# A change to a kernel

A Trainium2 kernel in Tile for eight cores. Each change is traced through the code before it is run; then its result is given, and at the end why.

## The kernel

This version passes the check below. Parts that the changes do not touch are left out, as marked.

~~~python
import numpy as np
from concourse import mybir
dt = mybir.dt
A = mybir.AluOpType
F = mybir.ActivationFunctionType
X = mybir.AxisListType
BF = dt.bfloat16
FP = dt.float32
def input_shard_spec():
    return {"L0_attn_x": (("core_a", "core_b", "hbm"), None, None)}
def _tables():
    p = np.arange(128)
    c32 = np.arange(32)
    cols = {}
    parts = []
    off = 0
    def add(name, a):
        nonlocal off
        a = np.asarray(a, np.float32).reshape(128, -1)
        cols[name] = (off, off + a.shape[1])
        parts.append(a)
        off += a.shape[1]
# ... lines 23 to 52 left out
    add("ex", np.tile(np.concatenate([tri, np.arange(1, 17)])[None], (128, 1)))
# ... lines 54 to 59 left out
def kernel(tc, ins, outs):
# ... lines 61 to 64 left out
    NB = bf_np.shape[1]
    tab_bf = nc.inline_tensor(bf_np.astype(ml_dtypes.bfloat16), name="tab_bf")
    V, S, G, T = nc.vector, nc.scalar, nc.gpsimd, nc.tensor
    import contextlib
    with contextlib.ExitStack() as es:
        cp = es.enter_context(tc.sbuf_pool(name="cp", bufs=1))
        wk = es.enter_context(tc.sbuf_pool(name="wk", bufs=2))
        w1p = es.enter_context(tc.sbuf_pool(name="w1p", bufs=1))
        pa = es.enter_context(tc.psum_pool(name="pa", bufs=4))
        pc = es.enter_context(tc.psum_pool(name="pc", bufs=2))
        pt = es.enter_context(tc.psum_pool(name="pt", bufs=2))
        def pbig(name="big"):
            return pa.tile([128, 512], FP, name=name, tag="big")
        def ptr(name="tr"):
            return pt.tile([128, 1024], BF, name=name, tag="tr")
        def perm(ap):
            return ap.rearrange("p (g h d) -> p g d h", g=4, h=4, d=8)
        NOS = mybir.DependencyInfo(mybir.DependencyClass.NoSync, mybir.DependencyReason.DATA)
        def after(x, y_):
            tc.add_manual_dep(x.ins, y_.ins.name, NOS, reason="table phase")
        pre = S.preload_act_table_set("natural_log_exp_and_others")
        VA = cp.tile([32, 32], BF, name="VA")
        VR = cp.tile([32, 128], BF, name="VR")
        G.memset(VA[:], 0.0)
        G.memset(VR[:], 0.0)
        cb = cp.tile([128, NB], BF, name="cb")
        xB = cp.tile([128, 8, 128], BF, name="xB")
# ... lines 92 to 98 left out
        def wload(name, rows, ncol, eng):
            k = rows // 128
            t = cp.tile([128, k, ncol], BF, name="ld_" + name)
            eng.dma_start(out=t[:], in_=ins[name][:, :].rearrange("(k p) f -> p k f", p=128))
            return t
        nc.sync.dma_start(out=xB[:, 4:8], in_=xsrc[:, 4:8])
        W0 = wload("L0_attn_W", 128, 128, nc.sync)
        nc.sync.dma_start(out=cb[:, c1:NB], in_=tab_bf[:, c1:NB])
        w1 = wload("L0_ffn_w1_w", 512, 128, nc.sync)
        w2 = wload("L0_ffn_w2_w", 512, 128, nc.sync)
        VROW = {}
        r = 0
        for s, n in (("L0_ffn_w1_s", 4), ("L0_ffn_w2_s", 4), ("L0_ffn_h1_s", 4), ("L0_ffn_h2_s", 4), ("L0_ffn_w3_s", 1),
                     ("L0_attn_o_norm_w", 1), ("L0_attn_o_norm_b", 1), ("L1_attn_bq", 1), ("L1_attn_bk", 1),
                     ("L1_attn_bv", 1), ("L1_attn_bo", 1), ("L1_ffn_b", 1)):
            G.dma_start(out=VR[r:r + n, :], in_=ins[s][:].rearrange("(k p) -> k p", p=128))
            VROW[s] = r
            r += n
        h1 = wload("L0_ffn_h1_w", 512, 512, nc.sync)
        h2 = wload("L0_ffn_h2_w", 512, 512, nc.sync)
        w3 = wload("L0_ffn_w3_w", 128, 512, nc.sync)
        Wq = wload("L1_attn_Wq", 128, 128, nc.sync)
        Wk = wload("L1_attn_Wk", 128, 128, nc.sync)
        Wv = wload("L1_attn_Wv", 128, 128, nc.sync)
        Wo = wload("L1_attn_Wo", 128, 128, nc.sync)
        LW = wload("L1_ffn_W", 128, 128, nc.sync)
        LV = wload("L1_ffn_V_r", 128, 32, nc.sync)
        LC = wload("L1_ffn_C", 128, 32, nc.sync)
        def c(name):
            a, b = cols[name]
            return cb[:, a:b]
        ident = c("ident")
        hmask = c("hmask")
        epsc = cp.tile([128, 2], FP, name="epsc")
        G.memset(epsc[:, 0:1], 1e-5)
        G.memset(epsc[:, 1:2], float(np.finfo(np.float32).eps) * 1e-5)
        rm = cp.tile([128, 4], FP, name="rm")
        V.tensor_copy(rm[:], c("rm"))
        eo = cp.tile([128, 2], FP, name="eo")
        V.tensor_copy(eo[:], c("eo"))
        tpa = ptr("pa0")
        T.transpose(tpa[0:32, 0:32], VA[:], ident[0:32, 0:32])
        VAT = cp.tile([32, 4], BF, name="VAT")
        V.tensor_copy(VAT[:], tpa[0:32, 0:4])
        MM = cp.tile([32, 2, 4], BF, name="MM")
        V.tensor_tensor(MM[:], VAT[:, 0:2].unsqueeze(2).to_broadcast([32, 2, 4]),
                        c("rm")[0:32].unsqueeze(1).to_broadcast([32, 2, 4]), A.mult)
        ppv = pbig("ppv")
        T.matmul(ppv[:, 0:4], c("ind")[0:32, :], VAT[:], start=True, stop=True)
        T.matmul(ppv[:, 4:12], c("indg")[0:32, :], MM[:].rearrange("p a b -> p (a b)"), start=True, stop=True)
        pv = cp.tile([128, 12], FP, name="pv")
        V.tensor_copy(pv[:], ppv[:, 0:12])
        kwc = pv[:, 3:4]
        lg = cp.tile([128, 5], FP, name="lg")
        et = cp.tile([128, 5], FP, name="et")
        def small_params():
# ... lines 155 to 160 left out
            lp = cp.tile([128, 5], FP, name="lp")
            V.tensor_scalar(lp[:], lg[:], 1.0, None, A.add)
            ll = cp.tile([128, 5], FP, name="ll")
# ... lines 164 to 166 left out
            lnl = cp.tile([128, 5], FP, name="lnl")
# ... lines 168 to 171 left out
            bp = cp.tile([128, 5], FP, name="bp")
# ... lines 173 to 177 left out
        ext = cp.tile([128, 136, 4], FP, name="ext")
        dtri = cp.tile([128, 120, 4], BF, name="dtri")
        lamb = cp.tile([128, 16, 4], BF, name="lamb")
        dm = cp.tile([128, 2, 4], BF, name="dm")
        dmf = cp.tile([128, 4], FP, name="dmf")
        lam16 = cp.tile([128, 1], FP, name="lam16")
        DG = cp.tile([128, 32], BF, name="DG")
        i32rep = cp.tile([128, 16, 32], BF, name="i32rep")
        resetr = cp.tile([128, 256], BF, name="resetr")
        lng = cp.tile([128, 1], FP, name="lng")
        ramp = cp.tile([128, 512], FP, name="ramp")
        Gq = cp.tile([128, 512], BF, name="Gq")
        def decay_tables():
            G.tensor_tensor(ext[:], c("ex").unsqueeze(2).to_broadcast([128, 136, 4]),
                            lnlam4.unsqueeze(1).to_broadcast([128, 136, 4]), A.mult)
            S.activation(ext[:], ext[:], F.Exp)
            G.tensor_copy(lamb[:], ext[:, 120:136])
            V.tensor_tensor(dtri[:], ext[:, 0:120], bp4.unsqueeze(1).to_broadcast([128, 120, 4]), A.mult)
            m15 = cp.tile([128, 1], FP, name="m15")
            G.tensor_copy(m15[:], c("m15"))
            S.activation(dmf[:], lnlam4, F.Exp, scale=m15[:])
            V.tensor_tensor(dmf[:], dmf[:], bp4, A.mult)
            for i in range(2):
                V.tensor_scalar(dm[:, i], dmf[:], eo[:, i:i + 1], None, A.mult)
            S.activation(lam16[:], lnlam_p, F.Exp, scale=16.0)
            V.tensor_scalar(DG[:], c("i32"), lam16[:], None, A.mult)
            V.tensor_scalar(lng[:], pv[:, 2:3], 1e-30, None, A.max)
            S.activation(lng[:], lng[:], F.Ln)
            return S.activation(Gq[:], ramp[:], F.Exp, scale=lng[:])
        def const_tables():
            G.iota(ramp[:], pattern=[[1, 512]], base=0, channel_multiplier=0, allow_small_or_imprecise_dtypes=True)
            G.tensor_copy(i32rep[:], c("i32").unsqueeze(1).to_broadcast([128, 16, 32]))
            G.tensor_copy(resetr[:].rearrange("p (f n) -> p f n", n=8),
                          c("reset").unsqueeze(1).to_broadcast([128, 32, 8]))
        xT = cp.tile([128, 2, 512], BF, name="xT")
        xnT = cp.tile([128, 2, 512], BF, name="xnT")
        kT = cp.tile([128, 2, 512], BF, name="kT")
        fT = cp.tile([128, 2, 512], BF, name="fT")
        kG = cp.tile([128, 2, 16, 32], BF, name="kG")
        phase = {"ln": pre}
        def rstd(psum, eps_i, name):
            n = psum.shape[-1]
            r = wk.tile([128, n], FP, name=name + "l")
            i_ln = S.activation(r[:], psum, F.Ln, bias=epsc[:, eps_i:eps_i + 1])
            if phase["ln"] is not None:
                after(i_ln, phase["ln"])
            r2 = wk.tile([128, n], BF, name=name + "r")
            last = S.activation(r2[:], r[:], F.Exp, scale=-0.5)
            return r2, last
        def layernorm(src_bf, dst, nm, cen):
            n = src_bf.shape[-1]
            pp_ = pbig(nm + "c")
            ps = pp_[:, 0:n]
            T.matmul(ps, c(cen), src_bf, start=True, stop=True)
            sq = wk.tile([128, n], BF, name="sqh")
            S.activation(sq[:], ps, F.Square)
            pq_ = pbig(nm + "v")
            pv_ = pq_[:, 0:n]
            T.matmul(pv_, c("ones"), sq[:], start=True, stop=True)
            r, _ = rstd(pv_, 0, "lnh")
            V.tensor_tensor(dst, ps, r[:], A.mult)
        def front(b):
            tp = ptr("xtr")
            for k in range(4):
                T.transpose(tp[:, 128 * k:128 * k + 128], xB[:, 4 * b + k, :], ident)
            if b:
                S.activation(xT[:, b], tp[:, 0:512], F.Copy)
            else:
                V.tensor_copy(xT[:, b], tp[:, 0:512])
            ps = pbig("c0")
            T.matmul(ps[:], c("cen"), xT[:, b], start=True, stop=True)
            pcp = pbig("cP")
            T.matmul(pcp[:], c("cenP"), xT[:, b], start=True, stop=True)
            sq = wk.tile([128, 512], BF, name="sq")
            S.activation(sq[:], ps[:], F.Square)
            p2 = pbig("kss")
            T.matmul(p2[:], c("hm8"), sq[:], start=True, stop=False)
            T.matmul(p2[:], c("epsn"), sq[:], start=False, stop=True)
            pv_ = pbig("v0")
            T.matmul(pv_[:], c("ones"), sq[:], start=True, stop=True)
            rr, _ = rstd(p2[:], 1, "kr")
            V.scalar_tensor_tensor(kT[:, b], pcp[:], kwc, rr[:], A.mult, A.mult)
            r0, last = rstd(pv_[:], 0, "ln")
            V.tensor_tensor(xnT[:, b], ps[:], r0[:], A.mult)
            return last
        def front2(b):
            sq2 = wk.tile([128, 512], BF, name="sq")
            S.activation(sq2[:], kT[:, b], F.Square)
            p3 = pbig("kss2")
            T.matmul(p3[:], c("hm"), sq2[:], start=True, stop=True)
            S.activation(fT[:, b], p3[:], F.Identity, scale=bp_p, bias=1.0)
        def wtrans(dst_ap, blocks):
            n = len(blocks)
            for i0 in range(0, n, 8):
                bl = blocks[i0:i0 + 8]
                tp = ptr("wtr")
                for i, a in enumerate(bl):
                    T.transpose(tp[:, 128 * i:128 * i + 128], a, ident)
                S.activation(dst_ap[:, 128 * i0:128 * (i0 + len(bl))], tp[:, 0:128 * len(bl)], F.Copy)
        def wtrans_perm(dst, src, permcol=True):
            tp = ptr("wtr")
            T.transpose(tp[:, 0:128], src, ident)
            if permcol:
                V.tensor_copy(dst.rearrange("p (g d h) -> p g d h", g=4, d=8, h=4), perm(tp[:, 0:128]))
            else:
                V.tensor_copy(dst, tp[:, 0:128])
        WT = cp.tile([128, 128], BF, name="WT")
        wtrans_perm(WT[:], W0[:, 0, :])
        pvn = cp.tile([128, 32], FP, name="pvn")
        pvb = cp.tile([128, 32], BF, name="pvb")
        pvp = cp.tile([128, 2], FP, name="pvp")
        bias0 = cp.tile([128, 384], BF, name="bias0")
        one5 = cp.tile([32, 512], BF, name="one5")
        VOB = cp.tile([32, 128], BF, name="VOB")
        w12T = cp.tile([128, 1024], BF, name="w12T")
        h1T = cp.tile([128, 4, 512], BF, name="h1T")
        h2T = cp.tile([128, 4, 512], BF, name="h2T")
        w3T = cp.tile([128, 512], BF, name="w3T")
        w3s = cp.tile([128, 512], BF, name="w3s")
        def pcol(n, k=0):
            return pvn[:, VROW[n] + k:VROW[n] + k + 1]
        def vec_params():
            tpv = ptr("pvr")
            T.transpose(tpv[:, 0:32], VR[:], ident[0:32, 0:32])
            V.tensor_copy(pvn[:], tpv[:, 0:32])
            G.tensor_copy(pvb[:], pvn[:])
            pq2 = pbig("bqk")
            rb = VROW["L1_attn_bq"]
            T.matmul(pq2[:, 0:2], c("pmT"), pvb[:, rb:rb + 2], start=True, stop=True)
            V.tensor_copy(pvp[:], pq2[:, 0:2])
            pb = pbig("bias0")
            def sel(n):
                return ident[0:32, VROW[n]:VROW[n] + 1].to_broadcast([32, 128])
            b0kv = pb[:, 0:256].rearrange("p (g w f) -> p g w f", g=4, w=2)
            for i, n in enumerate(("L1_attn_bk", "L1_attn_bv")):
                for g in range(4):
                    T.matmul(b0kv[:, g, i], sel(n),
                             VR[:, 32 * g:32 * g + 32].rearrange("p (h d) -> p d h", h=4), start=True, stop=True)
            T.matmul(pb[:, 256:384], sel("L1_attn_bo"), VR[:], start=True, stop=False)
            T.matmul(pb[:, 256:384], sel("L1_ffn_b"), VR[:], start=False, stop=True)
            V.tensor_copy(bias0[:], pb[:, 0:384])
            G.memset(one5[:], 1.0)
            ro = VROW["L0_attn_o_norm_b"]
            rof = cp.tile([32, 1], FP, name="rof")
            G.tensor_copy(rof[:], ident[0:32, ro:ro + 1])
            G.tensor_scalar(VOB[:], VR[:], rof[:], None, A.mult)
        def ffn_weights():
            wtrans(w12T[:], [w1[:, k, :] for k in range(4)] + [w2[:, k, :] for k in range(4)])
            G.tensor_scalar(w3s[:], w3[:, 0, :], pcol("L0_ffn_w3_s"), None, A.mult)
        def ffn_weights2():
            for hT, h in ((h1T, h1), (h2T, h2)):
                for i in (0, 2):
                    wtrans(hT[:, i:i + 2].rearrange("p a b -> p (a b)"),
                           [h[:, o, 128 * (i + j):128 * (i + j) + 128] for j in range(2) for o in range(4)])
            wtrans(w3T[:], [w3s[:, 128 * k:128 * k + 128] for k in range(4)])
        Xt = cp.tile([128, 2, 16, 2, 32], BF, name="Xt")
        def solve(b):
            kg = wk.tile([128, 16, 32], BF, name="kg")
            V.transpose(kg[:], kT[:, b].rearrange("p (c t) -> p t c", t=16))
            tpk = ptr("kGt")
            for n in range(16):
                for g in range(4):
                    gs = slice(32 * g, 32 * g + 32)
                    T.transpose(tpk[gs, 32 * n:32 * n + 32], kT[gs, b, 32 * n:32 * n + 32], c("i32")[gs, :])
            ps = pbig("s")
            for t in range(16):
                for g in range(4):
                    T.matmul(ps[32 * g:32 * g + 32, 32 * t:32 * t + 32],
                             xnT[:, b].rearrange("p (c t) -> p t c", t=16)[:, t, :],
                             WT[:, 32 * g:32 * g + 32], start=True, stop=True)
            S.activation(Xt[:, b, :, 0, :], ps[:].rearrange("p (t f) -> p t f", t=16), F.Copy)
            S.activation(kG[:, b].rearrange("p a b -> p (a b)"), tpk[:, 0:512], F.Copy)
            G.tensor_tensor(Xt[:, b, :, 1, :].rearrange("p t (d h) -> p t d h", h=4),
                            kg[:].rearrange("p t (d h) -> p t d h", h=4),
                            lamb[:].unsqueeze(2).to_broadcast([128, 16, 8, 4]), A.mult)
            pr = w1p.tile([128, 120, 32], BF, name="pr")
            o = 0
            for j in range(15):
                n = 15 - j
                V.tensor_tensor(pr[:, o:o + n], kg[:, j + 1:16],
                                kg[:, j:j + 1].to_broadcast([128, n, 32]), A.mult)
                o += n
            t1 = w1p.tile([128, 120, 16], BF, name="t1")
            V.tensor_tensor(t1[:], pr[:, :, 0:16], pr[:, :, 16:32], A.add)
            t2 = w1p.tile([128, 120, 8], BF, name="t2")
            V.tensor_tensor(t2[:], t1[:, :, 0:8], t1[:, :, 8:16], A.add)
            t3 = wk.tile([128, 120, 4], BF, name="t3")
            V.tensor_tensor(t3[:], t2[:, :, 0:4], t2[:, :, 4:8], A.add)
            N = wk.tile([128, 120, 4], BF, name="N")
            V.tensor_tensor(N[:], t3[:], dtri[:], A.mult)
            o = 0
            for j in range(15):
                n = 15 - j
                tm = wk.tile([128, 15, 64], BF, name="tm")
                V.tensor_tensor(
                    tm[:, 0:n].rearrange("p n (q h) -> p n q h", h=4),
                    Xt[:, b, j].rearrange("p w (d h) -> p (w d) h", h=4).unsqueeze(1).to_broadcast([128, n, 16, 4]),
                    N[:, o:o + n].unsqueeze(2).to_broadcast([128, n, 16, 4]), A.mult)
                xs = Xt[:, b, j + 1:16].rearrange("p t w f -> p t (w f)")
                V.tensor_tensor(xs, xs, tm[:, 0:n], A.add)
                o += n
        nhf = cp.tile([128, 2, 4, 512], BF, name="nhf")
        def ffn_a(b, prev):
            hh = wk.tile([128, 4, 512], BF, name="hh")
            for k in range(4):
                p1 = pbig("w1")
                T.matmul(p1[:], w12T[:, 128 * k:128 * k + 128], xnT[:, b], start=True, stop=True)
                a = wk.tile([128, 512], BF, name="sil")
                i_s = S.activation(a[:], p1[:], F.Silu, scale=pcol("L0_ffn_w1_s", k))
                for q in prev:
                    after(i_s, q)
                p2 = pbig("w2")
                T.matmul(p2[:], w12T[:, 512 + 128 * k:512 + 128 * k + 128], xnT[:, b], start=True, stop=True)
                a2 = wk.tile([128, 512], BF, name="lin")
                S.activation(a2[:], p2[:], F.Identity, scale=pcol("L0_ffn_w2_s", k))
                G.tensor_tensor(hh[:, k], a[:], a2[:], A.mult)
            return hh, i_s
        def ffn_b(b, hh, prev):
            for li, hT in (("L0_ffn_h1_s", h1T), ("L0_ffn_h2_s", h2T)):
                nh = wk.tile([128, 4, 512], BF, name="nh") if hT is h1T else nhf[:, b]
                for k in range(4):
                    p1 = pbig("hl")
                    for i in range(4):
                        T.matmul(p1[:], hT[:, i, 128 * k:128 * k + 128], hh[:, i], start=(i == 0), stop=(i == 3))
                    i_g = S.activation(nh[:, k], p1[:], F.Gelu, scale=pcol(li, k))
                    for q in prev:
                        after(i_g, q)
                hh = nh
            return i_g
        WqT = cp.tile([128, 128], BF, name="WqT")
        WkT = cp.tile([128, 128], BF, name="WkT")
        WvT = cp.tile([128, 128], BF, name="WvT")
        WoT = cp.tile([128, 128], BF, name="WoT")
        kvT = cp.tile([128, 4, 64], BF, name="kvT")
        WoM = cp.tile([128, 4, 128], BF, name="WoM")
        VC = cp.tile([128, 2, 128], BF, name="VC")
        WeT = cp.tile([128, 128], BF, name="WeT")
        def l1_weights():
            wtrans_perm(WqT[:], Wq[:, 0, :])
            wtrans_perm(WkT[:], Wk[:, 0, :])
            wtrans_perm(WvT[:], Wv[:, 0, :])
            wtrans_perm(WoT[:], Wo[:, 0, :], permcol=False)
            pwo = pbig("wo")
            T.matmul(pwo[:, 0:128], c("pmT"), WoT[:], start=True, stop=True)
            G.tensor_copy(kvT[:, :, 0:32], WkT[:].rearrange("p (g f) -> p g f", g=4))
            G.tensor_copy(kvT[:, :, 32:64], WvT[:].rearrange("p (g f) -> p g f", g=4))
            for i in range(4):
                V.tensor_scalar(WoM[:, i], pwo[:, 0:128], rm[:, i:i + 1], None, A.mult)
            G.memset(VC[:], 0.0)
            tpv = ptr("wtr")
            T.transpose(tpv[0:32, 0:128], LV[:, 0, :], ident)
            T.transpose(tpv[0:32, 128:256], LC[:, 0, :], ident)
            V.tensor_copy(VC[0:32, 0], tpv[0:32, 0:128])
            V.tensor_copy(VC[0:32, 1], tpv[0:32, 128:256])
            pw = pbig("weff")
            T.matmul(pw[:, 0:128], VC[:, 0], VC[:, 1], start=True, stop=False)
            T.matmul(pw[:, 0:128], LW[:, 0, :], ident, start=False, stop=True)
            V.tensor_copy(WeT[:], pw[:, 0:128])
        y = cp.tile([128, 2, 4, 128], BF, name="y")
        def scan_prep(b):
            KT = wk.tile([128, 512], BF, name="KT")
            WTt = wk.tile([128, 512], BF, name="WTt")
            V.transpose(KT[:].rearrange("p (c t) -> p t c", t=16), Xt[:, b, :, 1, :])
            V.transpose(WTt[:].rearrange("p (c t) -> p t c", t=16), Xt[:, b, :, 0, :])
            KG = wk.tile([128, 16, 32], BF, name="KG")
            WG = wk.tile([128, 16, 32], BF, name="WG")
            tpg = ptr("KWt")
            for n in range(16):
                for g in range(4):
                    gs = slice(32 * g, 32 * g + 32)
                    T.transpose(tpg[gs, 32 * n:32 * n + 32], KT[gs, 32 * n:32 * n + 32], c("i32")[gs, :])
            S.activation(KG[:].rearrange("p a b -> p (a b)"), tpg[:, 0:512], F.Copy)
            for n in range(16):
                for g in range(4):
                    gs = slice(32 * g, 32 * g + 32)
                    T.transpose(tpg[gs, 512 + 32 * n:512 + 32 * n + 32], WTt[gs, 32 * n:32 * n + 32], c("i32")[gs, :])
            S.activation(WG[:].rearrange("p a b -> p (a b)"), tpg[:, 512:1024], F.Copy)
            kdm = wk.tile([128, 16, 2, 32], BF, name="kdm")
            for e in range(2):
                G.tensor_tensor(kdm[:, :, e].rearrange("p n (d h) -> p n d h", h=4),
                                kG[:, b].rearrange("p n (d h) -> p n d h", h=4),
                                dm[:, e].unsqueeze(1).unsqueeze(1).to_broadcast([128, 16, 8, 4]), A.mult)
            PT = wk.tile([128, 16, 2, 32], BF, name="PT")
            for hf in range(2):
                pp = pbig("P")
                for g in range(4):
                    gs = slice(32 * g, 32 * g + 32)
                    T.matmul(pp[gs, :], DG[gs, :], i32rep[gs].rearrange("p a b -> p (a b)"), start=True, stop=True)
                for n in range(8):
                    for g in range(4):
                        gs = slice(32 * g, 32 * g + 32)
                        T.matmul(pp[gs, 64 * n:64 * n + 64], KG[gs, 8 * hf + n],
                                 kdm[gs, 8 * hf + n].rearrange("p e f -> p (e f)"), start=False, stop=True,
                                 skip_group_check=True)
                V.tensor_tensor(PT[:, 8 * hf:8 * hf + 8].rearrange("p n e f -> p (n e) f"),
                                pp[:].rearrange("p (n f) -> p n f", f=32),
                                hmask.unsqueeze(1).to_broadcast([128, 16, 32]), A.mult)
            return KT, WTt, WG, kdm, PT
        def chain(b, KT, WTt, WG, kdm, PT):
            Sa = wk.tile([128, 33, 32], BF, name="Sa")
            G.memset(Sa[:, 0], 0.0)
            for ci in range(31):
                n, e = ci // 2, ci % 2
                pch = pc.tile([128, 32], FP, name="ch", tag="ch")
                for g in range(4):
                    gs = slice(32 * g, 32 * g + 32)
                    T.matmul(pch[gs, :], kdm[gs, n, e], WG[gs, n], start=True, stop=(ci == 0))
                if ci:
                    for g in range(4):
                        gs = slice(32 * g, 32 * g + 32)
                        T.matmul(pch[gs, :], PT[gs, n, e], Sa[gs, ci], start=False, stop=True)
                S.activation(Sa[:, ci + 1], pch[:], F.Copy)
            return KT, WTt, Sa
        x1s = [cp.tile([128, 512], BF, name=f"x1_{b}") for b in range(2)]
        xn2s = [cp.tile([128, 512], BF, name=f"xn2_{b}") for b in range(2)]
        Cz = cp.tile([128, 2, 32, 8], BF, name="Cz")
        G.memset(Cz[:], 0.0)
        lay = [dict(), dict()]
        def post(b, h, KT, WTt, Sa):
            x1, xn2 = x1s[b], xn2s[b]
            hs = slice(256 * h, 256 * h + 256)
            Sm = wk.tile([128, 16, 32], BF, name="Sm")
            for q in range(2):
                V.tensor_tensor(Sm[:, 8 * q:8 * q + 8], Sa[:, 16 * h + 8 * q:16 * h + 8 * q + 8],
                                hmask.unsqueeze(1).to_broadcast([128, 8, 32]), A.mult)
            pwt = pbig("w")
            for ci in range(16):
                for g in range(4):
                    gs = slice(32 * g, 32 * g + 32)
                    tk = 256 * h + 16 * ci
                    T.matmul(pwt[gs, 16 * ci:16 * ci + 16], Sm[gs, ci], KT[gs, tk:tk + 16], start=True, stop=True)
            w1_ = wk.tile([128, 256], BF, name="w1_")
            V.tensor_tensor(w1_[:], pwt[:, 0:256], WTt[:, hs], A.add)
            w2_ = wk.tile([128, 256], BF, name="w2_")
            V.tensor_tensor(w2_[:], w1_[:], fT[:, b, hs], A.mult)
            yt = wk.tile([128, 256], BF, name="yt")
            layernorm(w2_[:], yt[:], "lo", "cenPN")
            pw3 = pbig("w3")
            p3 = pw3[:, 0:256]
            T.matmul(p3, ident, xT[:, b, hs], start=True, stop=False)
            T.matmul(p3, VOB[:], one5[:, 0:256], start=False, stop=False)
            for i in range(4):
                T.matmul(p3, w3T[:, 128 * i:128 * i + 128], nhf[:, b, i, hs], start=False, stop=(i == 3))
            V.scalar_tensor_tensor(x1[:, hs], yt[:], pcol("L0_attn_o_norm_w"), p3, A.mult, A.add)
            layernorm(x1[:, hs], xn2[:, hs], "l1", "cen")
        def layer1(b, h):
            x1, xn2 = x1s[b], xn2s[b]
            hs = slice(256 * h, 256 * h + 256)
            xh = xn2[:, hs]
            pq = pbig("q")
            T.matmul(pq[:, 0:256], WqT[:], xh, start=True, stop=True)
            T.matmul(pq[:, 256:512], WkT[:], xh, start=True, stop=True)
            qG = wk.tile([128, 256], BF, name="qG")
            V.scalar_tensor_tensor(qG[:], pq[:, 0:256], pvp[:, 0:1], Gq[:, hs], A.add, A.mult)
            qm = wk.tile([128, 4, 256], BF, name="qm")
            for i in range(4):
                V.tensor_scalar(qm[:, i], qG[:], rm[:, i:i + 1], None, A.mult)
            k1 = wk.tile([128, 256], BF, name="k1")
            S.activation(k1[:], pq[:, 256:512], F.Identity, bias=pvp[:, 1:2])
            kv = wk.tile([128, 8, 64], BF, name="kv")
            pkv = pbig("kv")
            for g in range(4):
                gs = slice(32 * g, 32 * g + 32)
                T.matmul(pkv[gs, :].rearrange("p (n f) -> p n f", n=8), c("ones")[:, 0:32],
                         bias0[:, 64 * g:64 * g + 64].unsqueeze(1).to_broadcast([128, 8, 64]),
                         start=True, stop=True)
            for n in range(8):
                for g in range(4):
                    gs = slice(32 * g, 32 * g + 32)
                    tk = 256 * h + 32 * n
                    T.matmul(pkv[gs, 64 * n:64 * n + 64], xn2[:, tk:tk + 32], kvT[:, g],
                             start=False, stop=True, skip_group_check=True)
            S.activation(kv[:].rearrange("p n f -> p (n f)"), pkv[:], F.Copy)
            pd_ = pbig("dS")
            pd = pd_[:, 0:256]
            if h:
                Sp = lay[b]["S1"][:].rearrange("p (f n) -> p f n", n=8)
                G.tensor_copy(Cz[:, b, :, 0:1], Sp[:, :, 7:8])
                T.matmul(pd, ident, Cz[:, b].rearrange("p f n -> p (f n)"), start=True, stop=True)
            for n in range(8):
# ... lines 558 to 561 left out
            S1 = wk.tile([128, 256], BF, name="S1", bufs=4)
            V.tensor_tensor_scan(S1[:], resetr[:], pd, 0.0, A.mult, A.add)
            lay[b]["S1"] = S1
            sc = wk.tile([128, 8, 128], BF, name="sc")
            R = wk.tile([128, 4, 256], BF, name="R")
            def scores(q):
                psc = pbig("sc")
                for n in range(4):
                    for g in range(4):
                        gs = slice(32 * g, 32 * g + 32)
                        tk = 32 * (4 * q + n)
                        T.matmul(psc[gs, 128 * n:128 * n + 128], k1[gs, tk:tk + 32], qm[gs, :, tk:tk + 32],
                                 start=True, stop=True)
                V.tensor_tensor(sc[:, 4 * q:4 * q + 4].rearrange("p n (h i) -> p (n h) i", i=32),
                                psc[:].rearrange("p (n i) -> p n i", i=32),
                                c("causal").unsqueeze(1).to_broadcast([128, 16, 32]), A.mult)
            def readout(q):
                pr_ = pbig("R")
                for n in range(4):
                    for g in range(4):
                        gs = slice(32 * g, 32 * g + 32)
                        m = 4 * q + n
                        tk = 32 * m
                        o_ = pr_[gs, 128 * n:128 * n + 128]
                        first = m == 0 and h == 0
                        T.matmul(o_, kv[gs, m, 32:64], sc[gs, m], start=True, stop=first)
                        if not first:
                            st = S1[gs].rearrange("p (f n) -> p n f", n=8)[:, m - 1] if m else Sp[gs, :, 7]
                            T.matmul(o_, st, qm[gs, :, tk:tk + 32], start=False, stop=True)
                S.activation(R[:, :, 128 * q:128 * q + 128].rearrange("p h (n i) -> p n h i", i=32),
                             pr_[:].rearrange("p (n h i) -> p n h i", n=4, h=4), F.Copy)
            scores(0)
            scores(1)
            readout(0)
            readout(1)
            po_ = pbig("o")
            po = po_[:, 0:256]
            T.matmul(po.rearrange("p (k f) -> p k f", k=2), c("ones"),
                     bias0[:, 256:384].unsqueeze(1).to_broadcast([128, 2, 128]), start=True, stop=True)
            for k in range(2):
                o_ = po[:, 128 * k:128 * k + 128]
                T.matmul(o_, xn2[:, 256 * h + k:256 * h + 256:2], WeT[:], start=False, stop=True, skip_group_check=True)
                T.matmul(o_, x1[:, 256 * h + k:256 * h + 256:2], ident, start=False, stop=True, skip_group_check=True)
            for k in range(2):
                o_ = po[:, 128 * k:128 * k + 128]
                for i in range(4):
                    T.matmul(o_, R[:, i, k::2], WoM[:, i], start=False, stop=True, skip_group_check=True)
            S.activation(y[:, b, 2 * h:2 * h + 2].rearrange("p k f -> p (k f)"), po, F.Copy)
        const_tables()
        front(0)
        lf = front(1)
        decay_tables()
        solve(0)
        front2(0)
        front2(1)
        vec_params()
        ffn_weights()
        hh0, i0 = ffn_a(0, [lf])
        hh1, i1 = ffn_a(1, [lf])
        ffn_weights2()
        l1_weights()
        g0 = ffn_b(0, hh0, [i0, i1])
        g1 = ffn_b(1, hh1, [i0, i1])
        pre2 = S.preload_act_table_set("natural_log_exp_and_others")
        after(pre2, g0)
        after(pre2, g1)
        phase["ln"] = pre2
        p0 = scan_prep(0)
        ch0 = chain(0, *p0)
        solve(1)
        p1 = scan_prep(1)
        ch1 = chain(1, *p1)
        every = cp.tile([128, 4, 8, 256], BF, name="every")
        oo = out[:, :, :].flatten().rearrange("(r u p f) -> u p r f", r=8, u=4, p=128)
        with tc.collective(replica_groups=[list(range(8))], shared_outs=[every[:]], sems=4) as cc:
            for u in range(4):
                b, h = u // 2, u % 2
                post(b, h, *(ch0, ch1)[b])
                layer1(b, h)
                cc.remote_dma_broadcast_einops(every[:, u], y[:, b, 2 * h:2 * h + 2].rearrange("p k f -> p (k f)"),
                                               remote_sem=cc.sems[u], repeat="R p f -> S p R f")
            for u in range(4):
                cc.wait_inc(cc.sems[u], 16, acquire=[every[:, u]])
                nc.sync.dma_start(out=oo[u], in_=every[:, u])
~~~

## The check

Each version is built for the chip and then run in the instruction-level simulator with its race detector on. The run must end, and the outputs must be finite and agree with the reference within bounds. A version can fail by a data race, a semaphore race, a deadlock, NaN or inf, wrong values, a read of memory that it has not written, or a refusal by the build. The simulator fills memory that was never written with NaN and refuses most reads of bytes that still belong to an earlier tile. Tile gives a tile its slot at its first write; tiles of one tag take their slots in the order in which the code first writes them, while other ready work may be reordered; a deadlock over slots is found when the kernel is built.

## Change 1, to the kernel above

~~~diff
--- before.py
+++ after.py
@@ -70,13 +70,12 @@
         cp = es.enter_context(tc.sbuf_pool(name="cp", bufs=1))
         wk = es.enter_context(tc.sbuf_pool(name="wk", bufs=2))
         w1p = es.enter_context(tc.sbuf_pool(name="w1p", bufs=1))
-        pa = es.enter_context(tc.psum_pool(name="pa", bufs=4))
+        pa = es.enter_context(tc.psum_pool(name="pa", bufs=3))
         pc = es.enter_context(tc.psum_pool(name="pc", bufs=2))
-        pt = es.enter_context(tc.psum_pool(name="pt", bufs=2))
-        def pbig(name="big"):
-            return pa.tile([128, 512], FP, name=name, tag="big")
-        def ptr(name="tr"):
-            return pt.tile([128, 1024], BF, name=name, tag="tr")
+        def pbig(name="big", st="A"):
+            return pa.tile([128, 512], FP, name=name, tag="big" + st)
+        def ptr(name="tr", st="B"):
+            return pa.tile([128, 1024], BF, name=name, tag="big" + st)
         def perm(ap):
             return ap.rearrange("p (g h d) -> p g d h", g=4, h=4, d=8)
         NOS = mybir.DependencyInfo(mybir.DependencyClass.NoSync, mybir.DependencyReason.DATA)
@@ -111,7 +110,7 @@
         for s, n in (("L0_ffn_w1_s", 4), ("L0_ffn_w2_s", 4), ("L0_ffn_h1_s", 4), ("L0_ffn_h2_s", 4), ("L0_ffn_w3_s", 1),
                      ("L0_attn_o_norm_w", 1), ("L0_attn_o_norm_b", 1), ("L1_attn_bq", 1), ("L1_attn_bk", 1),
                      ("L1_attn_bv", 1), ("L1_attn_bo", 1), ("L1_ffn_b", 1)):
-            G.dma_start(out=VR[r:r + n, :], in_=ins[s][:].rearrange("(k p) -> k p", p=128))
+            (G if r < 19 else nc.scalar).dma_start(out=VR[r:r + n, :], in_=ins[s][:].rearrange("(k p) -> k p", p=128))
             VROW[s] = r
             r += n
         h1 = wload("L0_ffn_h1_w", 512, 512, nc.sync)
@@ -143,7 +142,7 @@
         MM = cp.tile([32, 2, 4], BF, name="MM")
         V.tensor_tensor(MM[:], VAT[:, 0:2].unsqueeze(2).to_broadcast([32, 2, 4]),
                         c("rm")[0:32].unsqueeze(1).to_broadcast([32, 2, 4]), A.mult)
-        ppv = pbig("ppv")
+        ppv = pbig("ppv", "B")
         T.matmul(ppv[:, 0:4], c("ind")[0:32, :], VAT[:], start=True, stop=True)
         T.matmul(ppv[:, 4:12], c("indg")[0:32, :], MM[:].rearrange("p a b -> p (a b)"), start=True, stop=True)
         pv = cp.tile([128, 12], FP, name="pv")
@@ -224,20 +223,20 @@
             r2 = wk.tile([128, n], BF, name=name + "r")
             last = S.activation(r2[:], r[:], F.Exp, scale=-0.5)
             return r2, last
-        def layernorm(src_bf, dst, nm, cen):
+        def layernorm(src_bf, dst, nm, cen, st):
             n = src_bf.shape[-1]
-            pp_ = pbig(nm + "c")
+            pp_ = pbig(nm + "c", st)
             ps = pp_[:, 0:n]
             T.matmul(ps, c(cen), src_bf, start=True, stop=True)
             sq = wk.tile([128, n], BF, name="sqh")
             S.activation(sq[:], ps, F.Square)
-            pq_ = pbig(nm + "v")
+            pq_ = pbig(nm + "v", st)
             pv_ = pq_[:, 0:n]
             T.matmul(pv_, c("ones"), sq[:], start=True, stop=True)
             r, _ = rstd(pv_, 0, "lnh")
             V.tensor_tensor(dst, ps, r[:], A.mult)
         def front(b):
-            tp = ptr("xtr")
+            tp = ptr("xtr", "AB"[b])
             for k in range(4):
                 T.transpose(tp[:, 128 * k:128 * k + 128], xB[:, 4 * b + k, :], ident)
             if b:
@@ -246,14 +245,14 @@
                 V.tensor_copy(xT[:, b], tp[:, 0:512])
             ps = pbig("c0")
             T.matmul(ps[:], c("cen"), xT[:, b], start=True, stop=True)
-            pcp = pbig("cP")
+            pcp = pbig("cP", "B")
             T.matmul(pcp[:], c("cenP"), xT[:, b], start=True, stop=True)
             sq = wk.tile([128, 512], BF, name="sq")
             S.activation(sq[:], ps[:], F.Square)
             p2 = pbig("kss")
             T.matmul(p2[:], c("hm8"), sq[:], start=True, stop=False)
             T.matmul(p2[:], c("epsn"), sq[:], start=False, stop=True)
-            pv_ = pbig("v0")
+            pv_ = pbig("v0", "B")
             T.matmul(pv_[:], c("ones"), sq[:], start=True, stop=True)
             rr, _ = rstd(p2[:], 1, "kr")
             V.scalar_tensor_tensor(kT[:, b], pcp[:], kwc, rr[:], A.mult, A.mult)
@@ -266,21 +265,24 @@
             p3 = pbig("kss2")
             T.matmul(p3[:], c("hm"), sq2[:], start=True, stop=True)
             S.activation(fT[:, b], p3[:], F.Identity, scale=bp_p, bias=1.0)
-        def wtrans(dst_ap, blocks):
+        def wtrans(dst_ap, blocks, dve=False):
             n = len(blocks)
             for i0 in range(0, n, 8):
                 bl = blocks[i0:i0 + 8]
                 tp = ptr("wtr")
                 for i, a in enumerate(bl):
                     T.transpose(tp[:, 128 * i:128 * i + 128], a, ident)
-                S.activation(dst_ap[:, 128 * i0:128 * (i0 + len(bl))], tp[:, 0:128 * len(bl)], F.Copy)
+                if dve:
+                    V.tensor_copy(dst_ap[:, 128 * i0:128 * (i0 + len(bl))], tp[:, 0:128 * len(bl)])
+                else:
+                    S.activation(dst_ap[:, 128 * i0:128 * (i0 + len(bl))], tp[:, 0:128 * len(bl)], F.Copy)
         def wtrans_perm(dst, src, permcol=True):
             tp = ptr("wtr")
             T.transpose(tp[:, 0:128], src, ident)
             if permcol:
-                V.tensor_copy(dst.rearrange("p (g d h) -> p g d h", g=4, d=8, h=4), perm(tp[:, 0:128]))
+                S.activation(dst.rearrange("p (g d h) -> p g d h", g=4, d=8, h=4), perm(tp[:, 0:128]), F.Copy)
             else:
-                V.tensor_copy(dst, tp[:, 0:128])
+                S.activation(dst, tp[:, 0:128], F.Copy)
         WT = cp.tile([128, 128], BF, name="WT")
         wtrans_perm(WT[:], W0[:, 0, :])
         pvn = cp.tile([128, 32], FP, name="pvn")
@@ -299,13 +301,13 @@
         def vec_params():
             tpv = ptr("pvr")
             T.transpose(tpv[:, 0:32], VR[:], ident[0:32, 0:32])
-            V.tensor_copy(pvn[:], tpv[:, 0:32])
+            S.activation(pvn[:], tpv[:, 0:32], F.Copy)
             G.tensor_copy(pvb[:], pvn[:])
-            pq2 = pbig("bqk")
+            pq2 = pbig("bqk", "B")
             rb = VROW["L1_attn_bq"]
             T.matmul(pq2[:, 0:2], c("pmT"), pvb[:, rb:rb + 2], start=True, stop=True)
-            V.tensor_copy(pvp[:], pq2[:, 0:2])
-            pb = pbig("bias0")
+            S.activation(pvp[:], pq2[:, 0:2], F.Copy)
+            pb = pbig("bias0", "B")
             def sel(n):
                 return ident[0:32, VROW[n]:VROW[n] + 1].to_broadcast([32, 128])
             b0kv = pb[:, 0:256].rearrange("p (g w f) -> p g w f", g=4, w=2)
@@ -315,20 +317,20 @@
                              VR[:, 32 * g:32 * g + 32].rearrange("p (h d) -> p d h", h=4), start=True, stop=True)
             T.matmul(pb[:, 256:384], sel("L1_attn_bo"), VR[:], start=True, stop=False)
             T.matmul(pb[:, 256:384], sel("L1_ffn_b"), VR[:], start=False, stop=True)
-            V.tensor_copy(bias0[:], pb[:, 0:384])
+            S.activation(bias0[:], pb[:, 0:384], F.Copy)
             G.memset(one5[:], 1.0)
             ro = VROW["L0_attn_o_norm_b"]
             rof = cp.tile([32, 1], FP, name="rof")
             G.tensor_copy(rof[:], ident[0:32, ro:ro + 1])
             G.tensor_scalar(VOB[:], VR[:], rof[:], None, A.mult)
         def ffn_weights():
-            wtrans(w12T[:], [w1[:, k, :] for k in range(4)] + [w2[:, k, :] for k in range(4)])
-            G.tensor_scalar(w3s[:], w3[:, 0, :], pcol("L0_ffn_w3_s"), None, A.mult)
+            wtrans(w12T[:], [w1[:, k, :] for k in range(4)] + [w2[:, k, :] for k in range(4)], dve=True)
         def ffn_weights2():
             for hT, h in ((h1T, h1), (h2T, h2)):
                 for i in (0, 2):
                     wtrans(hT[:, i:i + 2].rearrange("p a b -> p (a b)"),
-                           [h[:, o, 128 * (i + j):128 * (i + j) + 128] for j in range(2) for o in range(4)])
+                           [h[:, o, 128 * (i + j):128 * (i + j) + 128] for j in range(2) for o in range(4)], dve=(hT is h1T))
+            G.tensor_scalar(w3s[:], w3[:, 0, :], pcol("L0_ffn_w3_s"), None, A.mult)
             wtrans(w3T[:], [w3s[:, 128 * k:128 * k + 128] for k in range(4)])
         Xt = cp.tile([128, 2, 16, 2, 32], BF, name="Xt")
         def solve(b):
@@ -339,7 +341,7 @@
                 for g in range(4):
                     gs = slice(32 * g, 32 * g + 32)
                     T.transpose(tpk[gs, 32 * n:32 * n + 32], kT[gs, b, 32 * n:32 * n + 32], c("i32")[gs, :])
-            ps = pbig("s")
+            ps = pbig("s", "B")
             for t in range(16):
                 for g in range(4):
                     T.matmul(ps[32 * g:32 * g + 32, 32 * t:32 * t + 32],
@@ -350,6 +352,8 @@
             G.tensor_tensor(Xt[:, b, :, 1, :].rearrange("p t (d h) -> p t d h", h=4),
                             kg[:].rearrange("p t (d h) -> p t d h", h=4),
                             lamb[:].unsqueeze(2).to_broadcast([128, 16, 8, 4]), A.mult)
+            return kg
+        def subst(b, kg):
             pr = w1p.tile([128, 120, 32], BF, name="pr")
             o = 0
             for j in range(15):
@@ -417,22 +421,22 @@
             wtrans_perm(WkT[:], Wk[:, 0, :])
             wtrans_perm(WvT[:], Wv[:, 0, :])
             wtrans_perm(WoT[:], Wo[:, 0, :], permcol=False)
-            pwo = pbig("wo")
+            pwo = pbig("wo", "B")
             T.matmul(pwo[:, 0:128], c("pmT"), WoT[:], start=True, stop=True)
             G.tensor_copy(kvT[:, :, 0:32], WkT[:].rearrange("p (g f) -> p g f", g=4))
             G.tensor_copy(kvT[:, :, 32:64], WvT[:].rearrange("p (g f) -> p g f", g=4))
             for i in range(4):
-                V.tensor_scalar(WoM[:, i], pwo[:, 0:128], rm[:, i:i + 1], None, A.mult)
+                S.activation(WoM[:, i], pwo[:, 0:128], F.Copy, scale=rm[:, i:i + 1])
             G.memset(VC[:], 0.0)
             tpv = ptr("wtr")
             T.transpose(tpv[0:32, 0:128], LV[:, 0, :], ident)
             T.transpose(tpv[0:32, 128:256], LC[:, 0, :], ident)
-            V.tensor_copy(VC[0:32, 0], tpv[0:32, 0:128])
-            V.tensor_copy(VC[0:32, 1], tpv[0:32, 128:256])
-            pw = pbig("weff")
+            S.activation(VC[0:32, 0], tpv[0:32, 0:128], F.Copy)
+            S.activation(VC[0:32, 1], tpv[0:32, 128:256], F.Copy)
+            pw = pbig("weff", "B")
             T.matmul(pw[:, 0:128], VC[:, 0], VC[:, 1], start=True, stop=False)
             T.matmul(pw[:, 0:128], LW[:, 0, :], ident, start=False, stop=True)
-            V.tensor_copy(WeT[:], pw[:, 0:128])
+            S.activation(WeT[:], pw[:, 0:128], F.Copy)
         y = cp.tile([128, 2, 4, 128], BF, name="y")
         def scan_prep(b):
             KT = wk.tile([128, 512], BF, name="KT")
@@ -459,7 +463,7 @@
                                 dm[:, e].unsqueeze(1).unsqueeze(1).to_broadcast([128, 16, 8, 4]), A.mult)
             PT = wk.tile([128, 16, 2, 32], BF, name="PT")
             for hf in range(2):
-                pp = pbig("P")
+                pp = pbig("P", "B")
                 for g in range(4):
                     gs = slice(32 * g, 32 * g + 32)
                     T.matmul(pp[gs, :], DG[gs, :], i32rep[gs].rearrange("p a b -> p (a b)"), start=True, stop=True)
@@ -494,13 +498,14 @@
         G.memset(Cz[:], 0.0)
         lay = [dict(), dict()]
         def post(b, h, KT, WTt, Sa):
+            st = "AB"[h]
             x1, xn2 = x1s[b], xn2s[b]
             hs = slice(256 * h, 256 * h + 256)
             Sm = wk.tile([128, 16, 32], BF, name="Sm")
             for q in range(2):
                 V.tensor_tensor(Sm[:, 8 * q:8 * q + 8], Sa[:, 16 * h + 8 * q:16 * h + 8 * q + 8],
                                 hmask.unsqueeze(1).to_broadcast([128, 8, 32]), A.mult)
-            pwt = pbig("w")
+            pwt = pbig("w", st)
             for ci in range(16):
                 for g in range(4):
                     gs = slice(32 * g, 32 * g + 32)
@@ -511,20 +516,21 @@
             w2_ = wk.tile([128, 256], BF, name="w2_")
             V.tensor_tensor(w2_[:], w1_[:], fT[:, b, hs], A.mult)
             yt = wk.tile([128, 256], BF, name="yt")
-            layernorm(w2_[:], yt[:], "lo", "cenPN")
-            pw3 = pbig("w3")
+            layernorm(w2_[:], yt[:], "lo", "cenPN", st)
+            pw3 = pbig("w3", st)
             p3 = pw3[:, 0:256]
             T.matmul(p3, ident, xT[:, b, hs], start=True, stop=False)
             T.matmul(p3, VOB[:], one5[:, 0:256], start=False, stop=False)
             for i in range(4):
                 T.matmul(p3, w3T[:, 128 * i:128 * i + 128], nhf[:, b, i, hs], start=False, stop=(i == 3))
             V.scalar_tensor_tensor(x1[:, hs], yt[:], pcol("L0_attn_o_norm_w"), p3, A.mult, A.add)
-            layernorm(x1[:, hs], xn2[:, hs], "l1", "cen")
+            layernorm(x1[:, hs], xn2[:, hs], "l1", "cen", st)
         def layer1(b, h):
+            st = "AB"[h]
             x1, xn2 = x1s[b], xn2s[b]
             hs = slice(256 * h, 256 * h + 256)
             xh = xn2[:, hs]
-            pq = pbig("q")
+            pq = pbig("q", st)
             T.matmul(pq[:, 0:256], WqT[:], xh, start=True, stop=True)
             T.matmul(pq[:, 256:512], WkT[:], xh, start=True, stop=True)
             qG = wk.tile([128, 256], BF, name="qG")
@@ -535,7 +541,7 @@
             k1 = wk.tile([128, 256], BF, name="k1")
             S.activation(k1[:], pq[:, 256:512], F.Identity, bias=pvp[:, 1:2])
             kv = wk.tile([128, 8, 64], BF, name="kv")
-            pkv = pbig("kv")
+            pkv = pbig("kv", st)
             for g in range(4):
                 gs = slice(32 * g, 32 * g + 32)
                 T.matmul(pkv[gs, :].rearrange("p (n f) -> p n f", n=8), c("ones")[:, 0:32],
@@ -548,7 +554,7 @@
                     T.matmul(pkv[gs, 64 * n:64 * n + 64], xn2[:, tk:tk + 32], kvT[:, g],
                              start=False, stop=True, skip_group_check=True)
             S.activation(kv[:].rearrange("p n f -> p (n f)"), pkv[:], F.Copy)
-            pd_ = pbig("dS")
+            pd_ = pbig("dS", st)
             pd = pd_[:, 0:256]
             if h:
                 Sp = lay[b]["S1"][:].rearrange("p (f n) -> p f n", n=8)
@@ -565,7 +571,7 @@
             sc = wk.tile([128, 8, 128], BF, name="sc")
             R = wk.tile([128, 4, 256], BF, name="R")
             def scores(q):
-                psc = pbig("sc")
+                psc = pbig("sc", st)
                 for n in range(4):
                     for g in range(4):
                         gs = slice(32 * g, 32 * g + 32)
@@ -576,7 +582,7 @@
                                 psc[:].rearrange("p (n i) -> p n i", i=32),
                                 c("causal").unsqueeze(1).to_broadcast([128, 16, 32]), A.mult)
             def readout(q):
-                pr_ = pbig("R")
+                pr_ = pbig("R", st)
                 for n in range(4):
                     for g in range(4):
                         gs = slice(32 * g, 32 * g + 32)
@@ -586,15 +592,15 @@
                         first = m == 0 and h == 0
                         T.matmul(o_, kv[gs, m, 32:64], sc[gs, m], start=True, stop=first)
                         if not first:
-                            st = S1[gs].rearrange("p (f n) -> p n f", n=8)[:, m - 1] if m else Sp[gs, :, 7]
-                            T.matmul(o_, st, qm[gs, :, tk:tk + 32], start=False, stop=True)
+                            stt = S1[gs].rearrange("p (f n) -> p n f", n=8)[:, m - 1] if m else Sp[gs, :, 7]
+                            T.matmul(o_, stt, qm[gs, :, tk:tk + 32], start=False, stop=True)
                 S.activation(R[:, :, 128 * q:128 * q + 128].rearrange("p h (n i) -> p n h i", i=32),
                              pr_[:].rearrange("p (n h i) -> p n h i", n=4, h=4), F.Copy)
             scores(0)
             scores(1)
             readout(0)
             readout(1)
-            po_ = pbig("o")
+            po_ = pbig("o", st)
             po = po_[:, 0:256]
             T.matmul(po.rearrange("p (k f) -> p k f", k=2), c("ones"),
                      bias0[:, 256:384].unsqueeze(1).to_broadcast([128, 2, 128]), start=True, stop=True)
@@ -611,35 +617,47 @@
         front(0)
         lf = front(1)
         decay_tables()
-        solve(0)
+        kg0 = solve(0)
+        ffn_weights()
+        vec_params()
+        kg1 = solve(1)
+        ffn_weights2()
+        subst(0, kg0)
         front2(0)
         front2(1)
-        vec_params()
-        ffn_weights()
         hh0, i0 = ffn_a(0, [lf])
         hh1, i1 = ffn_a(1, [lf])
-        ffn_weights2()
         l1_weights()
+        p0 = scan_prep(0)
+        ch0 = chain(0, *p0)
+        subst(1, kg1)
         g0 = ffn_b(0, hh0, [i0, i1])
         g1 = ffn_b(1, hh1, [i0, i1])
         pre2 = S.preload_act_table_set("natural_log_exp_and_others")
         after(pre2, g0)
         after(pre2, g1)
         phase["ln"] = pre2
-        p0 = scan_prep(0)
-        ch0 = chain(0, *p0)
-        solve(1)
         p1 = scan_prep(1)
         ch1 = chain(1, *p1)
         every = cp.tile([128, 4, 8, 256], BF, name="every")
         oo = out[:, :, :].flatten().rearrange("(r u p f) -> u p r f", r=8, u=4, p=128)
         with tc.collective(replica_groups=[list(range(8))], shared_outs=[every[:]], sems=4) as cc:
-            for u in range(4):
+            def send(u):
                 b, h = u // 2, u % 2
-                post(b, h, *(ch0, ch1)[b])
-                layer1(b, h)
                 cc.remote_dma_broadcast_einops(every[:, u], y[:, b, 2 * h:2 * h + 2].rearrange("p k f -> p (k f)"),
                                                remote_sem=cc.sems[u], repeat="R p f -> S p R f")
+            post(0, 0, *ch0)
+            post(0, 1, *ch0)
+            layer1(0, 0)
+            send(0)
+            layer1(0, 1)
+            send(1)
+            post(1, 0, *ch1)
+            post(1, 1, *ch1)
+            layer1(1, 0)
+            send(2)
+            layer1(1, 1)
+            send(3)
             for u in range(4):
                 cc.wait_inc(cc.sems[u], 16, acquire=[every[:, u]])
                 nc.sync.dma_start(out=oo[u], in_=every[:, u])
~~~

### Trace

1. The hunks, in order.
   - Pools: `pa` goes from 4 to 3 buffers and `pt` goes away. `pbig` and `ptr` now use tags `bigA` and `bigB` of `pa`.
   - The `VR` loads with r ≥ 19 move to `nc.scalar`.
   - `ppv` goes to B. `layernorm` takes `st`. `front` and `solve` split over A and B.
   - `wtrans` gains `dve`. `wtrans_perm`, `vec_params` and `l1_weights` evacuate PSUM on ScalarE, `WoM` by `F.Copy` with `scale=rm[:, i:i + 1]`.
   - `w3s` moves into `ffn_weights2`. `solve` splits into `solve` and `subst`.
   - `P` goes to B. `post` and `layer1` take `"AB"[h]`. An inner `st` becomes `stt`.
   - The main order changes: `solve(1)` and `chain(0)` come earlier, and each b runs both `post` calls before its `layer1` calls.

2. PSUM space. A `[128, 512]` FP tile is 2048 bytes per partition, and a `[128, 1024]` BF tile is also 2048: one bank each. Two tags of 3 give 6 banks, and `ch` takes 2. The sum is 8, exactly the eight banks the Trainium skill gives on its PSUM page. The old count was 4 + 2 + 2. Space fits.

3. The `VR` DMAs. r runs 0, 4, 8, 12, 16, 17, 18, 19, ... 23. From `L1_attn_bq` (19) to `L1_ffn_b` (23) the issuer is ScalarE, a hardware queue. Could this be a cast, which the skill's DMA page allows from GpSimd only? `VR` is BF. The input dtype is not printed, but `wload` already fills BF tiles from `ins[...]` on `nc.sync`, where a cast would be refused too; the biases most likely share that dtype. The name `setup_float32` leaves a small doubt. The memset before the loads and the transpose after them are tracked by Tile.

4. ScalarE operands. `perm(tp[:, 0:128])` is partition plus three free dims, the same rank that `readout` already gives to `S.activation`. PSUM may be read as bf16, and every destination is SBUF. For `WoM`, scale is a `[128,1]` FP column of `rm`, and the skill says that scale may be a per-partition pointer. `rm` is written by `V.tensor_copy(rm[:], c("rm"))` long before. `Copy` is in every table set, so the new copies do not disturb the phases. The builder's handling of `Copy` with a pointer scale is not printed, but no bias pointer is involved.

5. Names and moved reads.
   - `w3s` reads `pcol("L0_ffn_w3_s")`, so `pvn`: `vec_params()` precedes `ffn_weights2()`.
   - `ffn_weights()` now precedes `vec_params()`, but only transposes `w1` and `w2`.
   - `ffn_a` reads `w12T` and `pvn`, both written earlier.
   - `solve(1)` reads `lamb`, `xnT[:, 1]`, `kT[:, 1]` and `WT`, all written by `front(1)`, `decay_tables` and the early `wtrans_perm`.
   - `subst(b, kg)` uses only `kg`, `Xt`, `dtri` and its own tiles.
   - In `readout`, a leftover assignment to `st` would have made it local and unbound at `pbig("R", st)`; both uses are renamed to `stt`.
   - `small_params` and the `dS` loop of `layer1` are partly left out; nothing about them is assumed.

6. Can any slot wait form a cycle? A code-order run is feasible if each tile that reuses a slot is first written after the last printed use of the tile three earlier in its tag.
   - A, start: `xtr`, `c0`, `kss`, `c0'` (over `xtr`), `kss'` (over `c0`, last read by `xnT[:, 0]` in `front(0)`). Good.
   - B, start: `pa0`, `ppv`, `wtr`, `cP`, `v0`, `xtr'`, `cP'` (over `cP`, last read by `kT[:, 0]`), `v0'` (over `v0`). Good.
   - B, middle: `kGt`, `s`, `wtr`, `pvr`, `bqk`, `bias0`, `kGt`, `s`, five `wtr`, four `wtr`, `wo`, `wtr`, `weff`, `KWt`, `P`, `P`, `KWt`, `P`, `P`. Each is evacuated inside its own function before a third successor. `KWt` of b = 0 comes over `wo`, whose last reader is the `WoM` loop, earlier.
   - A, middle: two `kss2`, sixteen `w1`/`w2` tiles, then the `hl` tiles, each with one immediate reader.

7. `post` and `layer1` with three slots: `w`, `loc`, `lov`, then `w3` over `w` (read by `w1_`), `l1c` over `loc` (read for `yt`), `l1v` over `lov`. Then `q` over `w3` (read for `x1`), `kv` over `l1c`, `dS` over `l1v`, `sc` over `q` (read for `qG` and `k1`), `sc` over `kv`, `R` over `dS` (read by the scan), `R` over `sc`, `o` over the second `sc`. All last reads come earlier in the code.
   Across tags, `layer1(0, 1)` on B waits for `S1` of `layer1(0, 0)` on A, which precedes it and waits on no later B tile.

8. SBUF rings of two in `wk`. `kg` has only two tiles, so `kg0` survives until `subst(0, kg0)` although `kg1` is written first. `KT`, `WTt`, `Sa`, `hh` and `nh` each have exactly two tiles. `S1` has four tiles and `bufs=4`. `WG`, `kdm` and `PT`, which `chain` reads, also have exactly two tiles; `sq`, `sqh`, `lnhl`, `lnhr` and the other temporaries are consumed inside the main-order call that writes them. The single `pr`, `t1`, `t2` are finished in `subst(0)` before `subst(1)` writes them. No backward wait.

9. Manual edges. `i_s` follows `lf`; `i_g` follows `i0` and `i1`; `pre2` follows `g0` and `g1`; later `Ln` calls follow `pre2`. Every target precedes its source in code, even with `chain(0)` and `subst(1)` placed before `ffn_b`. The edges agree with step 6, so no cycle through them.

10. Accumulation bits. Banks now alternate between transposes and fp32 groups. Could stale bits matter? `P` opens each quadrant with `start=True` over 512 columns; `kv` and `o` do the same over the columns that they accumulate into; `R` pairs a start with one adjacent accumulate; `bias0` opens its accumulating group last. Whatever the bits are after a transpose, such a start resets them. For h = 1, `dS` opens with a start over 256 columns; its h = 0 opening is among the unseen lines.

11. Bank conflicts. A and B are separate banks, and a pool slot changes hands under Tile's dependencies, so an evacuation moved to ScalarE gets the same ordering as one on VectorE. Two live tiles never share a bank.

12. Collective. `send(0)` follows `layer1(0, 0)`, which writes `y[:, 0, 0:2]`; `send(1)`, `send(2)`, `send(3)` follow their own writers. Each still uses `cc.sems[u]` and `every[:, u]`, in order 0 to 3, and `cc.wait_inc(cc.sems[u], 16, ...)` is unchanged, with one broadcast per semaphore per core. Both `post` calls of a b write disjoint halves of `x1` and `xn2`, so nothing is overwritten before `layer1` reads it.

13. Values. `WoM` is the same product rounded to bf16; the copies are the same copies. The arithmetic gives the same values.

14. Weighing. No certain fault was found. The riskiest new access is the cut to three slots per tag with transposes sharing them; the per-tag order in steps 6 and 7 closes it, ending with `o` over a `sc` already read. What remains is the unprinted dtype of the bias inputs on the ScalarE queue, and the pointer scale on `Copy`, either of which would be a build refusal. The forecast is a pass.

Verdict before the run: it passes the check (chance of passing: 87 in 100).

### Result

The version passed the check.

## Why change 1 passed

A near version read memory that it had not written, or went out of bounds:

~~~text
concourse.bass_interp.WorkerFailure: Worker process crashed during simulation: 1 (exit code 1), 2 (exit code 1), 3 (exit code 1), 4 (exit code 1), 5 (exit code 1), 6 (exit code 1), 7 (exit code 1), 8 (exit code 1)
Worker 1 raised RuntimeError: Attempt to read data for sbuf tensor lamb_203 (id: 37) accessed memory that's uninitialized
(The other workers' errors are in this exception's `raised`, and on stderr.)
~~~

From that version to this one:

~~~diff
--- before.py
+++ after.py
@@ -617,6 +617,6 @@
         front(0)
         lf = front(1)
+        decay_tables()
         kg0 = solve(0)
-        decay_tables()
         ffn_weights()
         vec_params()
~~~

The most fragile place is the new main order, where `solve` is called early for both halves. `solve` reads `lamb` in its `G.tensor_tensor(Xt[:, b, :, 1, :]...)`, and the only writer of `lamb` is `G.tensor_copy(lamb[:], ext[:, 120:136])` inside `decay_tables`. Here `decay_tables()` stands between `lf = front(1)` and `kg0 = solve(0)`, so the write precedes both reads in the code.

The near version differs only in calling `decay_tables()` after `kg0 = solve(0)`. Its message names `lamb_203` as uninitialized. The message names the tensor but not the instruction; the only printed read of `lamb` traced before that call is the GpSimd multiply of `solve(0)`. The deciding rule comes from the code together with the message: dependencies are taken from the accesses in the order in which the code traces them, so a read traced before its writer has nothing to wait for. Tile's semaphores cannot repair such an order; the read simply goes first.

The other moved reads follow their printed writers in the same way: `w3s` after `vec_params()`, `subst(0, kg0)` after `decay_tables()` for `dtri`. PSUM fits: two tags of three banks plus two for `ch` make eight. On a chip nothing in that order would make the near version's multiply wait for the table; it was not run there.

The trace in hindsight. The forecast was right. Step 5 decided it: it put `decay_tables` before `solve(1)` for `lamb`, though it did not spell out `solve(0)`, the call the near version broke. Step 6's B list holds when recounted: `ffn_weights2` makes four eight-block transposes for `h1T` and `h2T` and one for `w3T`, five; `l1_weights` then makes four through `wtrans_perm`, and `ffn_weights`' own `wtr` stands before `pvr`. Step 1 is false where it says that `solve` splits over A and B: its `kGt` takes the default B of `ptr` and its `s` is `pbig("s", "B")`, so both are on B, as step 6 lists them. The result settles the doubts over the bias dtype on the ScalarE queue and the pointer scale on `Copy`. Step 10 left the h = 0 opening of `dS` to unseen lines.

To carry over. When calls in a kernel's main order are moved, check for each table a moved function reads that the function writing it is called earlier in the code, since Tile orders a read only after writes already traced.
